# Order in which TensorE issues row-bank jobs, pending P·V products and score-bank jobs within a step

A Trainium2 kernel in raw Bass, reviewed for correctness before it was run.

## The reference

~~~python
import numpy as np
import jax
import jax.numpy as jnp
def _softmax(x, axis=-1):
    return jax.nn.softmax(x, axis=axis)
def _gelu(x):
    return jax.nn.gelu(x, approximate=True)
def _silu(x):
    return jax.nn.silu(x)
def _sigmoid(x):
    return jax.nn.sigmoid(x)
def _layernorm(x, axis=-1, eps=1e-05):
    m = jnp.mean(x, axis=axis, keepdims=True)
    v = jnp.var(x, axis=axis, keepdims=True)
    return (x - m) / jnp.sqrt(v + eps)
def _scatter_add(tgt, idx, src, axis=0):
    return tgt.at[idx].add(src)
def _segment_sum(src, seg, n):
    return jax.ops.segment_sum(src, seg, n)
kernel_name = 'mk_seq_postln_d1_jaxref_r8_c8509b'
def setup_inputs(seed: int=0):
    np.random.seed(seed)
    _w = jnp.asarray
    def _L0_attn_setup():
        import jax, jax.numpy as jnp
        import numpy as np
        B, T, D, H = (2, 256, 128, 16)
        HD = D // H
        key = jax.random.key(seed)
        ks = jax.random.split(key, 9)
        w = lambda k, shp: jax.random.normal(k, shp, jnp.float32) * 0.02
        return {'x': jax.random.normal(ks[0], (B, T, D), jnp.float32), 'Wq': w(ks[1], (D, D)), 'bq': jnp.zeros((D,), jnp.float32), 'Wk': w(ks[2], (D, D)), 'bk': jnp.zeros((D,), jnp.float32), 'Wv': w(ks[3], (D, D)), 'bv': jnp.zeros((D,), jnp.float32), 'Wo': w(ks[4], (D, D)), 'bo': jnp.zeros((D,), jnp.float32), 'Wqs': w(ks[5], (3, HD)), 'bqs': jnp.zeros((3,), jnp.float32), 'Wks': w(ks[6], (3, HD)), 'bks': jnp.zeros((3,), jnp.float32), 'Wvs': w(ks[7], (3, HD)), 'bvs': jnp.zeros((3,), jnp.float32), 'temp': jnp.float32(1.0)}
    _L0_attn_in = _L0_attn_setup()
    def _L0_ffn_setup():
        import jax, jax.numpy as jnp
        import numpy as np
        HIDDEN = 128
        INTER = 512
        key = jax.random.key(seed)
        k1, k2, k3, k4, k5 = jax.random.split(key, 5)
        hidden_states = jax.random.normal(k1, (4, 256, HIDDEN), dtype=jnp.float32)
        W1 = jax.random.normal(k2, (HIDDEN, INTER), dtype=jnp.float32) * (1.0 / np.sqrt(HIDDEN))
        b1 = jax.random.normal(k3, (INTER,), dtype=jnp.float32) * 0.02
        W2 = jax.random.normal(k4, (INTER, HIDDEN), dtype=jnp.float32) * (1.0 / np.sqrt(INTER))
        b2 = jax.random.normal(k5, (HIDDEN,), dtype=jnp.float32) * 0.02
        return {'hidden_states': hidden_states, 'W1': W1, 'b1': b1, 'W2': W2, 'b2': b2}
    _L0_ffn_in = _L0_ffn_setup()
    _d = {'L0_attn_x': _L0_attn_in['x'], 'L0_attn_Wq': _L0_attn_in['Wq'], 'L0_attn_bq': _L0_attn_in['bq'], 'L0_attn_Wk': _L0_attn_in['Wk'], 'L0_attn_bk': _L0_attn_in['bk'], 'L0_attn_Wv': _L0_attn_in['Wv'], 'L0_attn_bv': _L0_attn_in['bv'], 'L0_attn_Wo': _L0_attn_in['Wo'], 'L0_attn_bo': _L0_attn_in['bo'], 'L0_attn_Wqs': _L0_attn_in['Wqs'], 'L0_attn_bqs': _L0_attn_in['bqs'], 'L0_attn_Wks': _L0_attn_in['Wks'], 'L0_attn_bks': _L0_attn_in['bks'], 'L0_attn_Wvs': _L0_attn_in['Wvs'], 'L0_attn_bvs': _L0_attn_in['bvs'], 'L0_attn_temp': _L0_attn_in['temp'], 'L0_ffn_W1': _L0_ffn_in['W1'], 'L0_ffn_b1': _L0_ffn_in['b1'], 'L0_ffn_W2': _L0_ffn_in['W2'], 'L0_ffn_b2': _L0_ffn_in['b2']}
    _x0 = _d['L0_attn_x']
    _d['L0_attn_x'] = jax.random.normal(jax.random.fold_in(jax.random.key(seed), 1), (4, 1024, 128), dtype=_x0.dtype)
    del _x0
    return _d
def reference(L0_attn_x, L0_attn_Wq, L0_attn_bq, L0_attn_Wk, L0_attn_bk, L0_attn_Wv, L0_attn_bv, L0_attn_Wo, L0_attn_bo, L0_attn_Wqs, L0_attn_bqs, L0_attn_Wks, L0_attn_bks, L0_attn_Wvs, L0_attn_bvs, L0_attn_temp, L0_ffn_W1, L0_ffn_b1, L0_ffn_W2, L0_ffn_b2):
    def _L0_attn_ref(x, Wq, bq, Wk, bk, Wv, bv, Wo, bo, Wqs, bqs, Wks, bks, Wvs, bvs, temp):
        import jax, jax.numpy as jnp
        import numpy as np
        B, T, D, H = (2, 256, 128, 16)
        HD = D // H
        Bx, Tx, Dx = x.shape
        split = lambda y: y.reshape(Bx, Tx, H, HD).transpose(0, 2, 1, 3)
        q = split(x @ Wq.T + bq)
        k = split(x @ Wk.T + bk)
        v = split(x @ Wv.T + bv)
        q_stp = q @ Wqs.T + bqs
        k3 = k @ Wks.T + bks
        v3 = v @ Wvs.T + bvs
        cross_kv = jnp.cross(k3, v3, axis=-1)
        scores = (jnp.einsum('bhqd,bhkd->bhqk', q, k) + jnp.einsum('bhqc,bhkc->bhqk', q_stp, cross_kv)) * temp
        attn = jax.nn.softmax(scores, axis=-1)
        out = jnp.einsum('bhqk,bhkd->bhqd', attn, v)
        out = out.transpose(0, 2, 1, 3).reshape(Bx, Tx, Dx)
        return out @ Wo.T + bo
    def _L0_ffn_ref(hidden_states, W1, b1, W2, b2):
        import jax, jax.numpy as jnp
        import numpy as np
        HIDDEN = 128
        INTER = 512
        h = jax.nn.relu(jnp.einsum('bsh,hi->bsi', hidden_states, W1) + b1)
        return jnp.einsum('bsi,ih->bsh', h, W2) + b2
    x = L0_attn_x
    x = _layernorm(x + _L0_attn_ref(x, L0_attn_Wq, L0_attn_bq, L0_attn_Wk, L0_attn_bk, L0_attn_Wv, L0_attn_bv, L0_attn_Wo, L0_attn_bo, L0_attn_Wqs, L0_attn_bqs, L0_attn_Wks, L0_attn_bks, L0_attn_Wvs, L0_attn_bvs, L0_attn_temp), axis=-1)
    x = _layernorm(x + _L0_ffn_ref(x, L0_ffn_W1, L0_ffn_b1, L0_ffn_W2, L0_ffn_b2), axis=-1)
    return x
_drawn_inputs = setup_inputs
def setup_inputs(seed=0):
    import zlib
    import numpy as np
    out = dict(_drawn_inputs(seed))
    spreads = {'L0_attn_bq': (0.0, 0.8),
     'L0_attn_bk': (0.0, 0.8),
     'L0_attn_bv': (0.0, 0.387),
     'L0_attn_bo': (0.0, 0.1),
     'L0_attn_bqs': (0.0, 0.8),
     'L0_attn_bks': (0.0, 0.8),
     'L0_attn_bvs': (0.0, 0.8)}
    factors = {'L0_attn_Wq': 8.0,
     'L0_attn_Wk': 8.0,
     'L0_attn_Wv': 8.0,
     'L0_attn_Wqs': 8.0,
     'L0_attn_Wks': 8.0,
     'L0_attn_Wvs': 8.0,
     'L0_ffn_b1': 5.084,
     'L0_ffn_b2': 3.42}
    for name, (base, spread) in spreads.items():
        noise = np.random.default_rng([zlib.crc32(name.encode()), seed]).standard_normal(out[name].shape)
        drawn = base * np.exp(spread * noise) if base else spread * noise
        out[name] = jnp.asarray(drawn.astype(out[name].dtype))
    for name, factor in factors.items():
        out[name] = (out[name] * factor).astype(out[name].dtype)
    return out
~~~

## The kernel before

This version passed the check below.

Parts that the change does not touch are left out, as marked.

~~~python
from contextlib import ExitStack
import numpy as np
import concourse.bass as bass
from concourse import mybir
F32 = mybir.dt.float32
BF16 = mybir.dt.bfloat16
ACT = mybir.ActivationFunctionType
ALU = mybir.AluOpType
AX_X = mybir.AxisListType.X
BATCH, TOK, D, H = 4, 1024, 128, 16
HD = D // H
INTER = 512
P = 128
HALF = TOK // 2
TILES = TOK // P
HT = HALF // P
GROUPS = 4
GH = H // GROUPS
UNITS = 2 * GROUPS
FC = INTER // P
KM = 6 * HD
KB = KM + 3
KS = KB + 3
WARMING = 16
C3 = 3 * H
CR = 64 + C3
VW = 32
EPS = 1e-5
ROWJ = ("max_rows", "norm", "wo", "ffn2", "v", "bd")
TWO_ONES = float(np.array([0x3F803F80], np.uint32).view(np.float32)[0])
SCORE_RING, ROW_RING = 3, 2
_W = {}
# ... lines 33 to 39 left out
W_COLS = _at
W_FIRST = _W["wvT"][0]
COL = {"bq": 0, "bk": 1, "bv": 2, "bksAC": 3, "bvsBD": 4, "temp": 5, "sign": 6, "b1": 7}
COUNTS = {
# ... lines 44 to 56 left out
    "max_split": {"max_split": 1, "dve_step": 3},
    "max_rows": {"row": 1, "max_stored": 16},
    "resid": {"resid": 16, "resid_bo": 1},
    "norm": {"row": 1, "dve_step": 1},
# ... lines 61 to 69 left out
NAMES = ("score", "row", "pv", "saved", "x", "split", "stored0", "stored1", "stored2", "stored3", "kb_stored", "loaded0", "loaded1", "loaded2", "loaded3",
         "staged", "max_split", "max_stored", "shift0", "shift1", "resid", "resid_bo", "ln_stats", "ln1", "x1_b2", "out",
         "out_stored", "dve_step", "pool_step")
LOAD_DMAS, LOAD_KB_DMAS, SHIFT_DMAS, STORE_DMAS = 4, 2, 2, 6
LEAD = 12
def counts_of(job):
# ... lines 76 to 80 left out
    if kind == "load_kb":
        return {f"loaded{i % GROUPS}": 16 * LOAD_KB_DMAS}
    if kind == "max_rows":
        return COUNTS[kind] | {f"shift{i % 2}": 16 * SHIFT_DMAS}
    return COUNTS[kind]
# ... lines 86 to 93 left out
PROJECT = {(0, 0): [("x_load", 0)], (0, 4): [("xT", 0)], (0, 5): [("xT", 1)], (1, 1): [("q", 0)], (1, 2): [("q", 1)],
# ... lines 95 to 98 left out
PROJECT_FIRST = [("xT", 0), ("xT", 1), ("q", 0), ("q", 1), ("split_first", (0, None)), ("ac", 0), ("ac", 1), ("bd", 0),
# ... lines 100 to 109 left out
def batch_steps(project_next, tail_before):
    steps = []
    for u in range(UNITS):
        for s in range(TILES):
# ... lines 114 to 116 left out
            if s == 5 and (u + 1 < UNITS or project_next):
                jobs.append(("max_rows", u + 1))
            if tail_before and (u, s) == (0, 1):
                jobs += [("load", -1), ("load_kb", -1), ("stage_v", -1)]
# ... lines 121 to 131 left out
            steps.append(Step((u, s), maxima, pv, u - 1 if s == 0 and any_before else None, jobs))
    if not project_next:
        steps.append(Step(None, [], (UNITS - 1, TILES - 1), UNITS - 1))
    return steps
def opening_steps():
    steps = [Step(jobs=[("weights", 0), ("x_load", 0)] + PROJECT_FIRST)]
    for step in range(LEAD):
        chain = [("max_split", 0), ("max_rows", 0)] if step == TILES else []
        steps.append(Step(maxima=max_tiles(step), jobs=chain))
    steps[-1].jobs.append(("warm", 0))
# ... lines 142 to 144 left out
class Segment:
    def __init__(self, steps):
# ... lines 147 to 149 left out
        for n, step in enumerate(steps):
# ... lines 151 to 155 left out
            if step.pv:
                self._count("pv", step.pv)
            if step.finished is not None:
                self._count("saved", step.finished)
            for job in step.jobs:
# ... lines 161 to 167 left out
def build(nc, x, w, out):
# ... lines 169 to 193 left out
    def wait(eng, sem, count):
        if not isinstance(count, int) or count > 0:
            eng.wait_ge(sem, count)
    def last_of_group(i):
# ... lines 198 to 200 left out
    with ExitStack() as ctx:
        def sb(name, shape, dt):
            return ctx.enter_context(nc.sbuf_tensor(name, shape, dt))
# ... lines 204 to 238 left out
        x1_b2 = sb("x1_b2", [P, HT, D], F32)
        x1T = sb("x1T", [P, HALF], F32)
        hid = sb("hid", [P, FC, HALF], F32)
        y = sb("y", [P, HT, D], F32)
        row_bank = [ctx.enter_context(nc.psum_tensor(f"row_bank{i}", [P, TOK], F32)) for i in range(ROW_RING)]
        score_bank = [ctx.enter_context(nc.psum_tensor(f"score_bank{i}", [P, HALF], F32)) for i in range(SCORE_RING)]
        pv_bank = ctx.enter_context(nc.psum_tensor("pv_bank", [P, HALF], F32))
        stacked = [nc.dram_tensor(f"stacked_{n}", (P, 6, TOK), BF16, kind="Internal").ap() for n in "qk"]
        stacked_kb = nc.dram_tensor("stacked_kb", (H, 3, TOK), BF16, kind="Internal").ap()
        stacked_max = nc.dram_tensor("stacked_max", (2, GH * 3 * HT, P), BF16, kind="Internal").ap()
        S = {n: ctx.enter_context(nc.semaphore(n)) for n in
             ("w_first", "w_rest", "cleared", "v_zeroed", "prepared", "score_filled", "score_read", "row_filled", "row_read",
              "pv_done", "attn_saved", "x_loaded", "parts_split", "group0_stored", "group1_stored",
              "group2_stored", "group3_stored", "kb_stored", "group0_loaded", "group1_loaded",
              "group2_loaded", "group3_loaded", "values_staged", "max_split", "max_stored", "shift0_loaded",
              "shift1_loaded", "resid_loaded", "resid_biased", "ln_stats", "rstd_ready", "ln1_done", "x1_biased", "out_ready", "out_stored",
              "dve_step", "pool_step")}
        group_stored = [S[f"group{g}_stored"] for g in range(GROUPS)]
        group_loaded = [S[f"group{g}_loaded"] for g in range(GROUPS)]
        shift_loaded = [S["shift0_loaded"], S["shift1_loaded"]]
        def W(name, a=0, n=None, rows=slice(0, P)):
            at, width = _W[name]
            return wt[rows, at + a:at + (width if n is None else a + n)]
        def col(name, i=0, rows=slice(0, P)):
            return W("cols", COL[name] + i, 1, rows)
        def half_of(t, h):
            return t[:, h * HALF:(h + 1) * HALF]
        def by_tile(bank):
            return bank.rearrange("p (t d) -> p t d", d=D)
        def head_rows(hh):
            return 64 * (hh % 2), hh // 2
        block = ctx.enter_context(nc.Block())
        @block.tensor
        def _(pe):
            def emit(seg):
                def score_slot(key):
                    n = seg.number["score", key] - 1
                    wait(pe, S["score_read"], seg.base["score"] + max(n - SCORE_RING + 1, 0))
                    return score_bank[n % SCORE_RING]
                def row_slot(key):
                    n = seg.number["row", key] - 1
                    wait(pe, S["row_read"], seg.base["row"] + max(n - ROW_RING + 1, 0))
                    return row_bank[n % ROW_RING]
                def scores(u, c, hh):
                    r, pair = head_rows(hh)
                    qh, g = divmod(u, GROUPS)
                    bank = score_slot(("exp", (u, c), hh))
                    rows = slice(r, r + KS)
                    nc.tensor.matmul(bank[:], k_op[rows, 2 * g + pair, c * P:(c + 1) * P],
                                     q_op[rows, 2 * g + pair, qh * HALF:(qh + 1) * HALF],
                                     start=True, stop=True).then_inc(S["score_filled"], 1)
                def max_pass(tiles):
                    for tile in tiles:
                        unit, t, hh = tile
                        r, pair = head_rows(hh)
                        qh, g = divmod(unit % UNITS, GROUPS)
                        if t == 0 and hh == 0:
                            wait(pe, group_loaded[g], seg.after(f"loaded{g}", ("load_kb", g)) if unit >= UNITS
                                 or unit < 2 else seg.after(f"loaded{g}", ("load_kb", g - GROUPS)))
                        bank = row_slot(("max", tile))
                        q0 = qh * HALF + t * P
                        for kh in range(2):
                            mm = nc.tensor.matmul(half_of(bank, kh), q_op[r:r + KB, 2 * g + pair, q0:q0 + P],
                                                  half_of(k_op[r:r + KB, 2 * g + pair], kh), start=True, stop=True)
                            if kh:
                                mm.then_inc(S["row_filled"], 1)
                            yield
                def values(u, c):
                    g = u % GROUPS
                    wait(pe, S["score_read"], seg.after("score", ("exp", (u, c), GH - 1)))
                    if c == 0:
                        wait(pe, S["attn_saved"], seg.after("saved", u - 1))
                        if u < GROUPS:
                            wait(pe, S["values_staged"], seg.after("staged", ("stage_v", u - GROUPS)))
                    for hh in range(GH):
                        mm = nc.tensor.matmul(pv_bank[VW * hh:VW * (hh + 1), :], v_cur[:, c, GH * g + hh, :],
                                              probs[:, c % 2, hh, :], start=(c == 0), stop=(c == TILES - 1))
                    mm.then_inc(S["pv_done"], 1)
                def job(kind, i):
                    if kind == "weights":
                        pe.wait_ge(S["w_first"], 16)
                        bank = score_slot((kind, i))
                        for n, (a, s, b) in enumerate((("wk", "selAC", "bk"), ("wv", "selBD", "bv"))):
                            nc.tensor.matmul(bank[:, n * CR:(n + 1) * CR], W(a), W(s), start=True, stop=True)
                            mm = nc.tensor.matmul(bank[0:CR, 2 * CR + n:2 * CR + n + 1], W(s), col(b),
                                                  start=True, stop=True)
                        mm.then_inc(S["score_filled"], 1)
                    elif kind == "xT":
                        wait(pe, S["x_loaded"], seg.after("x", ("x_load", 0)))
                        bank = score_slot((kind, i))
                        for t in range(HT):
                            mm = nc.tensor.transpose(bank[:, t * P:(t + 1) * P], x_in[:, HT * i + t, :], W("ident"))
                        mm.then_inc(S["score_filled"], 1)
                    elif kind in ("q", "ac"):
                        wait(pe, S["score_read"], seg.after("score", ("xT", i)))
                        if kind == "ac" and seg.opening:
                            pe.wait_ge(S["score_read"], seg.after("score", ("weights", 0)))
                        bank = score_slot((kind, i))
                        lhs, rows = (W("wqT"), P) if kind == "q" else (w_ac[:, 0:CR], CR)
                        nc.tensor.matmul(bank[0:rows, :], lhs, half_of(xT, i), start=True,
                                         stop=True).then_inc(S["score_filled"], 1)
                    elif kind == "bd":
                        bank = row_slot((kind, i))
                        nc.tensor.matmul(bank[0:CR, 0:HALF], w_ac[:, CR:2 * CR], half_of(xT, i), start=True,
                                         stop=True).then_inc(S["row_filled"], 1)
                    elif kind == "k":
                        wait(pe, S["row_read"], seg.after("row", ("bd", i)))
                        if seg.opening and i == 0:
                            pe.wait_ge(S["prepared"], 5)
                        bank = score_slot((kind, i))
                        nc.tensor.matmul(bank[:], W("wkT"), half_of(xT, i), start=True, stop=False)
                        nc.tensor.matmul(bank[:], wqs_s[0:CR, :], half_of(cross[0:CR], i), start=False,
                                         stop=True).then_inc(S["score_filled"], 1)
                    elif kind == "kbias":
                        bank = score_slot((kind, i))
                        nc.tensor.matmul(bank[0:H, :], bqs_s[0:CR, :], half_of(cross[0:CR], i), start=True,
                                         stop=True).then_inc(S["score_filled"], 1)
                    elif kind == "v":
                        if seg.opening:
                            pe.wait_ge(S["w_rest"], 16)
                        bank = by_tile(row_slot((kind, i))[:])
                        for t in range(TILES):
                            mm = nc.tensor.matmul(bank[:, t, :], xT[:, t * P:(t + 1) * P], W("wvT"),
                                                  start=True, stop=True)
                        mm.then_inc(S["row_filled"], 1)
                    elif kind == "max_rows":
                        wait(pe, S["max_split"], seg.after("max_split", ("max_split", i)))
                        bank = row_slot((kind, i))[:].bitcast(BF16)
                        alone(pe)
                        nc.tensor.transpose(bank[0:GH * 3 * HT, 0:P], max_parts[:].rearrange("p h r t -> p (h r t)"),
                                            ident_b[:]).then_inc(S["row_filled"], 1)
                    elif kind == "norm":
                        half, t = i
                        wait(pe, S["attn_saved"], seg.after("saved", GROUPS - 1 if half == 0 else -1))
                        bank = by_tile(row_slot((kind, i))[:])
                        for g in range(GROUPS):
                            mm = nc.tensor.transpose(bank[:, g, :], attn[:, half, g, t * P:(t + 1) * P], W("ident"))
                        mm.then_inc(S["row_filled"], 1)
                    elif kind == "warm":
                        for _ in range(WARMING):
                            nc.tensor.matmul(pv_bank[:], ident_b[:], half_of(parts[0][:, 0, :], 0),
                                             start=True, stop=True)
                    elif kind == "oT":
                        wait(pe, S["row_read"], seg.after("row", ("norm", (i, HT - 1))))
                        bank = score_slot((kind, i))
                        for t in range(HT):
                            mm = nc.tensor.transpose(bank[:, t * P:(t + 1) * P], o_tok[:, t, :], W("ident"))
                        mm.then_inc(S["score_filled"], 1)
                    elif kind == "wo":
                        wait(pe, S["score_read"], seg.after("score", ("oT", i)))
                        bank = by_tile(row_slot((kind, i))[:])
                        for t in range(HT):
                            mm = nc.tensor.matmul(bank[:, t, :], oT[:, t * P:(t + 1) * P], W("woT"),
                                                  start=True, stop=True)
                        mm.then_inc(S["row_filled"], 1)
                    elif kind == "x1T":
                        wait(pe, S["ln1_done"], seg.after("ln1", ("stats1", i)))
                        bank = score_slot((kind, i))
                        for t in range(HT):
                            mm = nc.tensor.transpose(bank[:, t * P:(t + 1) * P], x1[:, t, :], W("ident"))
                        mm.then_inc(S["score_filled"], 1)
                    elif kind == "ffn1":
                        half, c = i
                        wait(pe, S["score_read"], seg.after("score", ("x1T", half)))
                        bank = score_slot((kind, i))
                        nc.tensor.matmul(bank[:], W("w1", c * P, P), x1T[:], start=True,
                                         stop=True).then_inc(S["score_filled"], 1)
                    elif kind == "ffn2":
                        wait(pe, S["score_read"], seg.after("score", ("ffn1", (i, FC - 1))))
                        bank = by_tile(row_slot((kind, i))[:])
                        for t in range(HT):
                            for c in range(FC):
                                mm = nc.tensor.matmul(bank[:, t, :], hid[:, c, t * P:(t + 1) * P], W("w2", c * P, P),
                                                      start=(c == 0), stop=(c == FC - 1))
                        mm.then_inc(S["row_filled"], 1)
                for step in seg.steps:
                    rows = max_pass(step.maxima)
                    if step.exp:
                        u, c = step.exp
                        if c == 0:
                            key = ("max_rows", u)
                            wait(pe, shift_loaded[u % 2], seg.after(f"shift{u % 2}", key))
                        for hh in range(GH):
                            if hh == GH - 1 and not step.maxima and step.pv:
                                values(*step.pv)
                            scores(u, c, hh)
                            next(rows, None)
                    for _ in rows:
                        pass
                    for kind, i in step.jobs:
                        if kind == "max_rows":
                            job(kind, i)
                    if step.pv and (step.maxima or not step.exp):
                        values(*step.pv)
                    for kind, i in step.jobs:
                        if not (kind == "max_rows"):
                            job(kind, i)
            program(pe, emit)
        @block.scalar
        def _(act):
            def emit(seg):
                def filled(key):
                    n = seg.number["score", key] - 1
                    wait(act, S["score_filled"], seg.base["score"] + n + 1)
                    return score_bank[n % SCORE_RING]
                def job(kind, i):
                    if kind == "weights":
                        bank = filled((kind, i))
                        nc.scalar.activation(w_ac[:], bank[:, 0:2 * CR], ACT.Identity)
                        nc.scalar.activation(b_ac[0:CR, 0:1], bank[0:CR, 2 * CR:2 * CR + 1], ACT.Identity,
                                             bias=col("bksAC", rows=slice(0, CR)))
                        nc.scalar.activation(b_ac[0:CR, 1:2], bank[0:CR, 2 * CR + 1:2 * CR + 2], ACT.Identity,
                                             bias=col("bvsBD", rows=slice(0, CR))).then_inc(S["score_read"], 1)
                    elif kind == "xT":
                        bank = filled((kind, i))
                        nc.scalar.activation(half_of(xT, i), bank[:], ACT.Identity).then_inc(S["score_read"], 1)
                    elif kind == "ac":
                        bank = filled((kind, i))
                        if seg.opening and i == 0:
                            act.wait_ge(S["score_read"], seg.after("score", ("weights", 0)))
                        nc.scalar.activation(half_of(k3v[0:CR], i), bank[0:CR, :], ACT.Identity,
                                             bias=b_ac[0:CR, 0:1]).then_inc(S["score_read"], 1)
                    elif kind in ("q", "k", "kbias"):
                        bank = filled((kind, i))
                        which = ("q", "k", "kbias").index(kind)
                        if i == 0:
                            wait(act, S["parts_split"], seg.base["split"])
                        if kind == "q":
                            if seg.opening and i == 0:
                                act.wait_ge(S["prepared"], 1)
                            nc.scalar.activation(half_of(val[0], i), bank[:], ACT.Identity, scale=col("temp"),
                                                 bias=bq_t[:]).then_inc(S["score_read"], 1)
                        elif kind == "k":
                            nc.scalar.activation(half_of(val[1], i), bank[:], ACT.Identity,
                                                 bias=col("bk")).then_inc(S["score_read"], 1)
                        else:
                            nc.scalar.activation(half_of(val[2][0:H], i), bank[0:H, :],
                                                 ACT.Identity).then_inc(S["score_read"], 1)
                    elif kind == "oT":
                        bank = filled((kind, i))
                        nc.scalar.activation(oT[:], bank[:], ACT.Identity).then_inc(S["score_read"], 1)
                    elif kind == "x1T":
                        bank = filled((kind, i))
                        nc.scalar.activation(x1T[:], bank[:], ACT.Identity).then_inc(S["score_read"], 1)
                    elif kind == "ffn1":
                        bank = filled((kind, i))
                        nc.scalar.activation(hid[:, i[1], :], bank[:], ACT.Relu,
                                             bias=col("b1", i[1])).then_inc(S["score_read"], 1)
                for step in seg.steps:
                    if step.exp:
                        u, c = step.exp
                        wait(act, S["pv_done"], seg.after("pv", divmod(TILES * u + c - 2, TILES)))
                        for hh in range(GH):
                            bank = filled(("exp", (u, c), hh))
                            nc.scalar.activation(probs[:, c % 2, hh, :], bank[:], ACT.Exp).then_inc(S["score_read"], 1)
                    if step.finished is not None:
                        wait(act, S["pv_done"], seg.after("pv", step.pv))
                        qh, g = divmod(step.finished % UNITS, GROUPS)
                        nc.scalar.activation(attn[:, qh, g, :], pv_bank[:], ACT.Identity).then_inc(S["attn_saved"], 1)
                    for kind, i in step.jobs:
                        job(kind, i)
            act.wait_ge(S["w_first"], 16)
            program(act, emit)
        @block.vector
        def _(dve):
            done = [0]
            def emit(seg):
                done[0] = 0
                def then(ins):
                    done[0] += 1
                    ins.then_inc(S["dve_step"], 1)
                    dve.wait_ge(S["dve_step"], seg.base["dve_step"] + done[0])
                def filled(key):
                    n = seg.number["row", key] - 1
                    wait(dve, S["row_filled"], seg.base["row"] + n + 1)
                    return row_bank[n % ROW_RING]
                def statistics(tiles):
                    for t in tiles:
                        last = nc.vector.bn_stats(stats[:, t, :], pre_ln[:, t, :])
                    return last
                def mean_and_variance(to, done_sem):
                    then(statistics(range(HT // 2, HT)))
                    alone(dve)
                    for t in range(HT):
                        last = nc.vector.bn_aggr(mean_var[:, t, :], stats[:, t, :])
                    last.then_inc(S["ln_stats"], 1)
                    if seg.closing:
                        dve.wait_ge(S["rstd_ready"], 1 if to is x1 else 2)
                        if to is y:
                            dve.wait_ge(S["out_stored"], seg.base["out_stored"])
                        for t in range(HT):
                            last = nc.vector.tensor_scalar(to[:, t, :], pre_ln[:, t, :], mean_var[:, t, 0:1],
                                                           rstd[:, t:t + 1], ALU.subtract, ALU.mult)
                        last.then_inc(done_sem, 1)
                def job(kind, i):
                    if kind == "bd":
                        bank = filled((kind, i))
                        dve.wait_ge(S["score_read"], seg.after("score", ("ac", i)))
                        nc.vector.scalar_tensor_tensor(out=half_of(cross[0:CR], i), in0=bank[0:CR, 0:HALF],
                                                       scalar=b_ac[0:CR, 1:2], in1=half_of(k3v[0:CR], i),
                                                       op0=ALU.add, op1=ALU.mult).then_inc(S["row_read"], 1)
                    elif kind == "split_first":
                        which, half = i
                        rows, name = ((P, "q"), (P, "k"), (H, "kbias"))[which]
                        cols = slice(0, TOK) if half is None else slice(HALF * half, HALF * (half + 1))
                        v, part, r = val[which][0:rows, cols], parts[which][0:rows, :, cols], rest[0:rows, cols]
                        dve.wait_ge(S["score_read"], seg.after("score", (name, 1 if half is None else half)))
                        wait(dve, S["parts_split"], seg.after("split", (kind, i)) - 1)
                        then(nc.vector.tensor_copy(part[:, 0, :], v))
                        then(nc.vector.tensor_tensor(r, v, part[:, 0, :], ALU.subtract))
                        then(nc.vector.tensor_copy(part[:, 1, :], r))
                        nc.vector.tensor_tensor(part[:, 2, :], r, part[:, 1, :],
                                                ALU.subtract).then_inc(S["parts_split"], 1)
                    elif kind == "v":
                        bank = filled((kind, i))
                        wait(dve, S["values_staged"], seg.after("staged", ("stage_v", -1)))
                        bv = W("bv_row").unsqueeze(1).broadcast_to([P, TILES, D])
                        nc.vector.tensor_tensor(v_next[:], by_tile(bank[:]), bv, ALU.add).then_inc(S["row_read"], 1)
                    elif kind == "max_split":
                        buf = i % 2
                        tile = ("max", (i, HT - 1, GH - 1))
                        dve.wait_ge(S["row_read"], seg.after("row", tile))
                        nm, r = neg_max[:, buf], max_rest
                        then(nc.vector.tensor_copy(max_parts[:, :, 0, :], nm))
                        then(nc.vector.tensor_tensor(r[:, 0], nm, max_parts[:, :, 0, :], ALU.subtract))
                        then(nc.vector.tensor_copy(max_parts[:, :, 1, :], r[:, 0]))
                        nc.vector.tensor_tensor(max_parts[:, :, 2, :], r[:, 0], max_parts[:, :, 1, :],
                                                ALU.subtract).then_inc(S["max_split"], 1)
                    elif kind == "max_rows":
                        bank = filled((kind, i))
                        wait(dve, S["max_stored"], seg.after("max_stored", (kind, i)) - 16)
                        nc.vector.tensor_copy(max_row[:], bank[:].bitcast(BF16)[0:GH * 3 * HT, 0:P])\
                            .then_inc(S["row_read"], 1)
                    elif kind == "norm":
                        bank = filled((kind, i))
                        heads = bank[:, 0:GROUPS * P].rearrange("p (h r) -> p h r", r=VW)
                        then(nc.vector.reciprocal(recip[:, i[1], :], heads[:, :, HD]))
                        nc.vector.tensor_tensor(o_tok[:, i[1], :].rearrange("p (h d) -> p h d", d=HD),
                                                heads[:, :, 0:HD], recip[:, i[1], :].unsqueeze(2).broadcast_to([P, H, HD]),
                                                ALU.mult).then_inc(S["row_read"], 1)
                    elif kind == "wo":
                        bank = filled((kind, i))
                        wait(dve, S["resid_biased"], seg.after("resid_bo", ("resid", i)))
                        wait(dve, S["out_ready"], seg.after("out", ("stats2", i)) - 1)
                        b = by_tile(bank[:, 0:HALF])
                        nc.vector.tensor_tensor(pre_ln[:], b, resid_bo[:], ALU.add).then_inc(S["row_read"], 1)
                        dve.wait_ge(S["row_read"], seg.after("row", (kind, i)))
                        statistics(range(HT // 2))
                    elif kind == "ffn2":
                        bank = filled((kind, i))
                        wait(dve, S["x1_biased"], seg.after("x1_b2", ("stats1", i)))
                        b = by_tile(bank[:, 0:HALF])
                        nc.vector.tensor_tensor(pre_ln[:], b, x1_b2[:], ALU.add).then_inc(S["row_read"], 1)
                        dve.wait_ge(S["row_read"], seg.after("row", (kind, i)))
                        statistics(range(HT // 2))
                    elif kind == "stats1":
                        mean_and_variance(x1, S["ln1_done"])
                    elif kind == "stats2":
                        mean_and_variance(y, S["out_ready"])
                for step in seg.steps:
                    for tile in step.maxima:
                        unit, t, hh = tile
                        bank = filled(("max", tile))
                        nc.vector.tensor_reduce(neg_max[:, unit % 2, hh, t:t + 1], bank[:], AX_X, ALU.max,
                                                negate=True).then_inc(S["row_read"], 1)
                    for kind, i in step.jobs:
                        job(kind, i)
            nc.vector.memset(k_op[:].rearrange("p a t -> p (a t)").bitcast(F32), TWO_ONES).then_inc(S["cleared"], 1)
            dve.wait_ge(S["w_first"], 16)
            nc.vector.tensor_scalar(bq_t[:], col("bq"), col("temp"), None, ALU.mult).then_inc(S["prepared"], 1)
            nc.vector.tensor_copy(ident_b[:], W("ident")).then_inc(S["prepared"], 1)
            dve.wait_ge(S["w_rest"], 16)
            nc.vector.tensor_scalar(wqs_s[0:CR], W("wqs", rows=slice(0, CR)), col("sign", rows=slice(0, CR)), None,
                                    ALU.mult).then_inc(S["prepared"], 1)
            nc.vector.tensor_scalar(bqs_s[0:CR], W("bqs", rows=slice(0, CR)), col("sign", rows=slice(0, CR)),
                                    col("temp", rows=slice(0, CR)), ALU.mult, ALU.mult).then_inc(S["prepared"], 1)
            nc.vector.memset(minus_half[:], -0.5).then_inc(S["prepared"], 1)
            program(dve, emit)
        @block.gpsimd
        def _(pool):
            def emit(seg):
                done = [0]
                def then(ins):
                    done[0] += 1
                    ins.then_inc(S["pool_step"], 1)
                    pool.wait_ge(S["pool_step"], seg.base["pool_step"] + done[0])
# ... lines 625 to 638 left out
                def job(kind, i):
# ... lines 640 to 654 left out
                    elif kind == "stage_v":
                        pool.wait_ge(S["row_read"], seg.after("row", ("v", min(i, 0))))
                        if not seg.opening:
                            pool.wait_ge(S["pv_done"], seg.after("pv", last_of_group(i)))
                        alone(pool)
# ... lines 660 to 694 left out
        def _(sp):
# ... lines 696 to 698 left out
            def emit(seg):
                def job(kind, i):
# ... lines 701 to 729 left out
                    elif kind == "load":
                        g = i % GROUPS
                        sp.wait_ge(group_stored[g], seg.after(f"stored{g}", ("store", i)))
                        alone(sp)
                        if not seg.opening:
                            sp.wait_ge(S["pv_done"], seg.after("pv", last_of_group(i)))
                        for j in range(2):
# ... lines 737 to 743 left out
                    elif kind == "load_kb":
# ... lines 745 to 747 left out
                        for j in range(2):
                            heads = slice(GH * g + j, GH * (g + 1), 2)
                            sp.dma_start(k_op[64 * j + KM:64 * j + KB, 2 * g:2 * g + 2, :],
                                         stacked_kb[heads].rearrange("h r t -> r h t")).then_inc(group_loaded[g], 16)
                    elif kind == "max_rows":
                        sp.wait_ge(S["row_read"], seg.after("row", (kind, i)))
                        sp.dma_start(stacked_max[i % 2], max_row[:]).then_inc(S["max_stored"], 16)
# ... lines 755 to 811 left out
def kernel(**inputs):
# ... lines 813 to 816 left out
    x, w = (nc.dram_tensor(n, a.shape, F32, kind="ExternalInput").ap() for n, a in arrays.items())
    out = nc.dram_tensor("out", (BATCH, TOK, D), F32, kind="ExternalOutput").ap()
# ... lines 819 to 821 left out
~~~

## The change

Within each step, TensorE should issue every job that fills a row bank before the step's deferred P·V matmuls and before the jobs that use score banks. VectorE empties the row banks, so filling them earlier should give it work sooner while TensorE continues with `values` and the remaining jobs. Previously only `max_rows` had this priority; the list `ROWJ` extends it to `norm`, `wo`, `ffn2`, `v` and `bd`. Order inside each ring is kept, so slot numbers and semaphore counts stay as they were.

~~~diff
--- before.py
+++ after.py
@@ -425,14 +425,14 @@
                             next(rows, None)
                     for _ in rows:
                         pass
                     for kind, i in step.jobs:
-                        if kind == "max_rows":
+                        if kind in ROWJ:
                             job(kind, i)
                     if step.pv and (step.maxima or not step.exp):
                         values(*step.pv)
                     for kind, i in step.jobs:
-                        if not (kind == "max_rows"):
+                        if not (kind in ROWJ):
                             job(kind, i)
             program(pe, emit)
         @block.scalar
         def _(act):
~~~

## The check

The check is the build for the chip, then a run in the instruction-level simulator with its race detector on. The run must end, and the outputs must be finite and agree with the reference within bounds. The ways it can end:

A. it passes
B. a data race: two accesses to the same memory (SBUF, PSUM or DRAM) that nothing orders, a PSUM bank conflict among them
C. a semaphore race: a wait that different increments can meet, or an increment or clear that is not ordered with a wait and can change what the wait sees
D. deadlock or hang: instructions wait on each other for ever, whether the build finds the cycle, the simulator stops, or the run times out
E. NaN or inf turns up in an output or on the way
F. wrong values: finite, but they differ from the reference by more than the check allows
G. a read of memory that was never written or still holds another tile's data, or an access out of bounds
H. the build refuses the kernel: no space, an operand or instruction that the hardware rules do not allow, or a check of the builder such as low-precision accumulation
I. the chip stops the program with an error

## The review, before the run

**Ring numbering.** The two loops split `step.jobs` stably. Row jobs keep their order among themselves, and so do score jobs. `seg.number["row", key]` and `seg.number["score", key]` therefore still match the order of the fills, and `row_filled` and `score_filled` get the same totals. VectorE, ScalarE, Pool and SP code is untouched. Safe.

**What is lost.** The order between some row jobs and the score jobs of the same step was carried only by TensorE program order. Several jobs depend on it.

**Opening step, the place of least trust.** `opening_steps` puts everything into one step: `Step(jobs=[("weights", 0), ("x_load", 0)] + PROJECT_FIRST)`. `PROJECT_FIRST` begins xT 0, xT 1, q 0, q 1, split_first, ac 0, ac 1, bd 0. The step has no `exp`, `pv` or `maxima`. The new first loop therefore runs `bd` 0, `bd` 1 and then `v` ahead of `weights`, `xT`, `q` and `ac`. The listing cuts off the rest of `PROJECT_FIRST`. However, `bd` works on `half_of(xT, i)`, so it has two halves. `v` has its own `seg.opening` branch, and the later opening steps shown carry only maxima, `max_split`, `max_rows` and `warm`.

Trace of TensorE with `ROW_RING` = 2 and base 0:
- `bd` 0 has n = 0, so `row_slot` waits for max(0-2+1, 0) = 0, which is no wait. The matmul reads `w_ac[:, CR:2 * CR]` and `half_of(xT, 0)`. ScalarE has written neither. The job has no wait of its own; it relied on `ac` having waited for `score_read`.
- `bd` 1 has n = 1, again no wait, and makes the same premature reads.
- `v` waits for `w_rest`, which arrives by DMA. It then has n = 2 and needs `row_read` >= 1.

Who can raise `row_read`?
- The first increment is VectorE's `bd` 0. VectorE first meets `split_first (0, None)`, which waits for `score_read` after `("q", 1)`. Its `bd` then waits for `score_read` after `("ac", 0)`.
- ScalarE gives those increments only after `filled(("weights", 0))`, then xT, q and ac. Its first wait in these jobs is `score_filled` >= 1.
- TensorE's `weights`, `xT`, `q` and `ac` now stand behind `v`.

The cycle is TensorE at `v`, then VectorE at `split_first`, then ScalarE at `weights`, then back to TensorE. `score_filled` stays at 0 and nothing outside the cycle can raise it.

**Unwritten reads.** The two `bd` matmuls execute before the stall, on SBUF that holds the simulator's NaN fill. If the simulator rejects such operands at once, the report would be NaN or an unwritten read. Their results sit in `row_bank[0]` and `row_bank[1]`, and VectorE never reaches them.

**Race?** ScalarE's writes of `w_ac` and `xT` wait on `score_filled` increments that come after the `bd` matmuls in TensorE order. The early reads are therefore ordered before the writes. They are wrong but not racing.

**Later steps.** `wo` waits for `score_read` of `("oT", i)`, and `ffn2` waits for `score_read` of `("ffn1", (i, FC - 1))`. Either would stall the same way if it shared a step with its producer. That schedule is not shown. `norm` ahead of `values` is safe only where the `attn_saved` it awaits does not depend on that step's `pv`. The closing step that finishes the last unit has no jobs, so it is safe.

**PSUM.** Row, score and `pv_bank` tensors are separate: 2×2 + 3 + 1 = 8 banks, and each row or score fill is guarded by `row_slot` or `score_slot`. `values` still waits for its last `exp` tile and for `attn_saved`. Safe.

**Shapes, dtypes, numerics, build rules.** No instruction changes its operands. Safe.

A: 3%, B: 4%, C: 1%, D: 48%, E: 22%, F: 2%, G: 18%, H: 1%, I: 1%.

Forecast: D

## The result

The version read memory that it had not written, or went out of bounds.

~~~text
RuntimeError: Attempt to read data for sbuf tensor w_ac (id: 8) accessed memory that's uninitialized
~~~

## The repair

A later version passed the same check. Against the failing version:

~~~diff
--- before.py
+++ after.py
@@ -20,19 +20,18 @@
 FC = INTER // P
 KM = 6 * HD
 KB = KM + 3
 KS = KB + 3
 WARMING = 16
 C3 = 3 * H
 CR = 64 + C3
 VW = 32
 EPS = 1e-5
-ROWJ = ("max_rows", "norm", "wo", "ffn2", "v", "bd")
 TWO_ONES = float(np.array([0x3F803F80], np.uint32).view(np.float32)[0])
 SCORE_RING, ROW_RING = 3, 2
 _W = {}
 _at = 0
 for _name, _width in (
     ("ident", P), ("wqT", P), ("wkT", P), ("wk", P), ("wv", P), ("selAC", CR), ("selBD", CR), ("cols", 16),
     ("wvT", P), ("wqs", P), ("bqs", H), ("bv_row", P), ("woT", P), ("bo_row", P), ("b2_row", P),
     ("w1", INTER), ("w2", INTER)):
     _W[_name] = (_at, _width)
@@ -420,24 +419,24 @@
                             wait(pe, shift_loaded[u % 2], seg.after(f"shift{u % 2}", key))
                         for hh in range(GH):
                             if hh == GH - 1 and not step.maxima and step.pv:
                                 values(*step.pv)
                             scores(u, c, hh)
                             next(rows, None)
                     for _ in rows:
                         pass
                     for kind, i in step.jobs:
-                        if kind in ROWJ:
+                        if False:
                             job(kind, i)
                     if step.pv and (step.maxima or not step.exp):
                         values(*step.pv)
                     for kind, i in step.jobs:
-                        if not (kind in ROWJ):
+                        if not (False):
                             job(kind, i)
             program(pe, emit)
         @block.scalar
         def _(act):
             def emit(seg):
                 def filled(key):
                     n = seg.number["score", key] - 1
                     wait(act, S["score_filled"], seg.base["score"] + n + 1)
                     return score_bank[n % SCORE_RING]
~~~

## Which parts matter

Each of these was run through the same check:

- only the part of the repair at lines 429 to 429 (from `if kind in ROWJ:`) of the failing version: deadlocked ("DeadlockException: Deadlock detected! / simulate(): machine quiescent with 17 timeline(s) still parked — deadlock: /   core 0 I-4946: parked on SemWait { wait: SyncWait { sync_type: semaphore, id: 105, ant_name: Some("score_filled"), wait_mode: sem_ge_imm, wait_value: Some(8), wait_reg: None }, receive_overhead_ns: 8 }")
- only the part of the repair at lines 434 to 434 (from `if not (kind in ROWJ):`) of the failing version: read memory that it had not written, or went out of bounds, as before
- the repair without its part at lines 29 to 29 (from `ROWJ = ("max_rows", "norm", "wo", "ffn2", "v", "bd")`) of the failing version: passed the check

## Why

**The cause.** Two lines together issue the row-bank jobs of a step before all its other jobs: `if kind in ROWJ:` in the first loop and `if not (kind in ROWJ):` in the second. `ROWJ` contains `"bd"`. In the opening segment that puts `bd` ahead of the jobs that prepare its operands.

**The order of events.** `opening_steps` builds one step with `jobs=[("weights", 0), ("x_load", 0)] + PROJECT_FIRST`. `PROJECT_FIRST` begins with xT 0, xT 1, q 0, q 1, `split_first`, ac 0, ac 1 and bd 0. The step has no `exp`, `pv` or `maxima`, so the first loop is the first thing TensorE issues there, and `bd` 0 is its first job.

`bd` 0 calls `row_slot`. With n = 0 the count is max(0 - 2 + 1, 0) = 0, and `wait` emits nothing for a count of 0, taking the opening base as 0. The job has no other wait. Its matmul at once reads `w_ac[:, CR:2 * CR]` and `half_of(xT, i)`.

In the shown code only ScalarE's `weights` job writes `w_ac`, after `filled((kind, i))`. That needs a `score_filled` increment from TensorE's own `weights` job, which now stands behind `bd` in TensorE order. So `w_ac` is unwritten on every run, whatever the timing, and the tool names `w_ac`.

**What was lost.** In the earlier order, `ac` ran before `bd` and carried the waits `bd` relies on. `ac` waits for `score_read` after `("xT", i)` and, in the opening, after `("weights", 0)`. `max_rows` could be hoisted because it waits for `max_split` itself. `bd` has no such wait.

**The repair.** `if False:` empties the first loop, and `if not (False):` sends every job through the second loop in list order. `bd` then follows `ac` again. This restores the dependency, so it is a cure and does not merely quiet the check.

The runs of parts agree:
- With only line 434 changed, row jobs are still issued early and then again. The unwritten read remains.
- With only line 429 changed, row jobs are issued by neither loop. The run deadlocks with a wait for `score_filled` 8.
- Deleting the `ROWJ` definition is irrelevant, since the repair without that part passes.

The count 8 in the deadlock fits the shown code. `weights` fills 1 score bank, and `xT`, `q` and `ac` fill 2 each, 7 in all. If the eighth is `k` 0, TensorE waits there for `row_read` after `bd` 0. That `bd` was never issued, while ScalarE waits for the eighth fill. The rest of `PROJECT_FIRST` is left out, so `k` 0 as the eighth is an inference.

**Scope.** Moving `max_rows` behind `values` is not needed. The version before the change hoists `max_rows` alone and passed.

**Not settled.** The read stopped the run, so nothing shows whether the failing version would also have hung further on at `v`. Nor do the runs show whether `wo`, `ffn2` or `norm` would fail in later segments.

## On a chip

Probably harmful, though no chip run is shown. By the code, the early `bd` matmuls would use whatever SBUF held, because nothing makes TensorE wait for `w_ac` or `xT`. If `bd` 1 and `v` are in the same opening step, TensorE would then wait at `v` for a `row_read` that cannot arrive. An unsatisfiable set of semaphore waits is the first of the usual causes of a kernel hang that the Trainium skill's page "Debugging Trainium Hangs" lists.

## The review in hindsight

The review found the cause and chose the wrong letter. It placed `bd` 0 at the front of TensorE's opening work, worked out that `row_slot` waits for 0, and named the premature reads of `w_ac` and `xT`.

It went wrong in ranking the two consequences. It wrote: "If the simulator rejects such operands at once, the report would be NaN or an unwritten read." Its forecast then put most weight on the run getting past those reads to the wait at `v`, giving D 48% and G 18%.

The question was which failure comes first. Its own trace put two matmuls with no wait before the first blocking instruction, so the unwritten read had to precede the stall. The review also had the written state of `w_ac` right: its only shown writer is ScalarE's `weights` job, which waits for a TensorE fill placed after `bd`. The deadlock it described may well lie behind the read, but the run ended before reaching it.

## What to carry to other kernels

When jobs on one engine are hoisted by kind, list what each hoisted job reads and find the wait that protects it. If that wait sits in another job, the two jobs' program order is part of the synchronisation. Here `max_rows` had its own wait and could move, while `bd` depended on waits in `ac`. Check the opening segment especially, where the first ring waits are zero and buffers are still unwritten, and when a reorder causes several failures, ask which instruction executes first.
